# A change to a kernel

A Trainium2 kernel in raw Bass. Each change is traced through the code before it is run; then its result is given, and at the end why.

## The inputs

From the reference program:

~~~python
kernel_name = 'mk_adaln_ffn_d2_seqx_r8_36c87a'
~~~

The reference program's inputs, by name, type and shape:

~~~text
x: float32 [128, 32, 256]
itok_B_0_7: int32 [128]
L0_cond_weights: float32 [8, 32, 32]
L0_ffn_Wg: float32 [256, 4]
L0_ffn_bg: float32 [4]
L0_ffn_W1: float32 [4, 256, 1024]
L0_ffn_W2: float32 [4, 1024, 256]
L1_cond_Wg: float32 [256, 1024]
L1_cond_Wu: float32 [256, 1024]
L1_cond_Wd: float32 [1024, 256]
L1_cond_Ag: float32 [8, 256, 16]
L1_cond_Bg: float32 [8, 16, 1024]
L1_cond_Au: float32 [8, 256, 16]
L1_cond_Bu: float32 [8, 16, 1024]
L1_cond_Ad: float32 [8, 1024, 16]
L1_cond_Bd: float32 [8, 16, 256]
L1_ffn_weight: float32 [256, 256]
L1_ffn_scale_weight: float32 [256]
L1_ffn_bias: float32 [256]
~~~

## The kernel

This version passes the check below. Parts that the changes do not touch are left out, as marked.

~~~python
import concourse.bass as bass
from concourse import mybir
from contextlib import ExitStack
import numpy as np
P = 128
TOK, D, HID = 4096, 256, 1024
G = TOK // P
E, CAP = 4, 1024
Q = CAP // P
KD, KH = D // P, HID // P
BT = 512
GB = BT // P
NB0, NB1 = E * CAP // BT, TOK // BT
NAD = 8
C = 6
SB = BT // 32
# ... lines 17 to 20 left out
RANK = 16
# ... lines 22 to 44 left out
def adaln_moe_lora(nc, A, outT):
# ... lines 46 to 49 left out
    x1_rows = nc.dram_tensor("x1_rows", (TOK + P, D), f32).ap()
    b_rows = nc.dram_tensor("b_rows", (2 * P, ROWB), f32).ap()
    ctx = ExitStack()
    with ctx:
        offset_of = {}
        cursor = [(nc.sbuf_base + 63) // 64 * 64]
        def sb(name, shape, dt):
            t = nc.alloc_sbuf_tensor_at(name, shape, dt, offset=cursor[0])
            offset_of[name] = cursor[0]
            cursor[0] += (int(np.prod(shape[1:])) * (2 if dt == bf16 else 4) + 31) // 32 * 32
            assert cursor[0] <= nc.sbuf_usable_end, (name, cursor[0])
            return t
        def two(name, shape):
            return sb(name + "_hi", shape, f32r), sb(name + "_lo", shape, f32r)
        def sem(name):
            return ctx.enter_context(nc.semaphore(name))
# ... lines 66 to 74 left out
        ident, iota, before, restart = vf["ident"], vf2["iota"], vf2["before"], vf2["restart"]
        cols, out_bias, gate_b, wf_scale = vf2["cols"], vf2["out_bias"], vf2["gate_b"], vf2["scale"]
# ... lines 77 to 81 left out
        ident_r = sb("ident_r", [P, P], f32r)
        warm = sb("warm", [P, 1], f32)
        adapter_mask, sample_at = before, vi["sample"]
# ... lines 85 to 89 left out
        pair_at = sb("pair_at", [P, NB1 * 2], i32)
        b_row_f, b_row = sb("b_row_f", [P, 2, NB1], f32), sb("b_row", [P, NB1], i32)
        x1_row = sb("x1_row", [P, NB1 * GB], i32)
        slot_row = sb("slot_row", [P, E, Q], i32)
        slot_p = sb("slot_p", [P, E, Q], f32)
        layer1_at = cursor[0]
        wg, wu = two("wg", [P, KD, HID]), two("wu", [P, KD, HID])
        wd = two("wd", [P, KH, D])
        a_all = two("a_all", [P, 2 * KD + KH, P])
# ... lines 99 to 103 left out
        cursor[0] = b_at
# ... lines 105 to 111 left out
        cursor[0] = layer1_at
# ... lines 113 to 120 left out
        cursor[0] = work_at
        w1, w2 = two("w1", [P, KD, HID]), two("w2", [P, KH, D])
        w1_raw, w2_raw = sb("w1_raw", [P, KD, HID], f32), sb("w2_raw", [P, KH, D], f32)
        pos_r, pos_q = sb("pos_r", [P, E, G], bf16), sb("pos_q", [P, E, G], bf16)
# ... lines 125 to 132 left out
        xg = sb("xg", [P, GB, D], f32)
# ... lines 134 to 141 left out
        cursor[0] = top_at
        a_pair = [sb(f"a_pair{i}", [P, 2 * KD + KH, 4, 32], f32r) for i in range(2)]
        cursor[0] = work_at
        xT = [sb(f"xT{i}", [P, KD, BT], f32) for i in range(8)]
        cursor[0] = onehot_at
        wdT = sb("wdT", [P, KD, HID], f32)
        assert cursor[0] <= late_at
        cursor[0] = onehot_at
# ... lines 150 to 162 left out
        assert cursor[0] <= late_at
        cursor[0] = hid_at
        bdT = sb("bdT", [P, KD, P], f32)
        wfT = sb("wfT", [P, KD, D], f32)
        wfT_s = sb("wfT_s", [P, KD, D], f32)
# ... lines 168 to 179 left out
        assert cursor[0] <= y_sb_at, (cursor[0], y_sb_at)
        cursor[0] = y_sb_at
        zeros, subj_f = sb("zeros", [P, D], f32), sb("subj_f", [P, G], f32)
        before_b, ones_b = sb("before_b", [P, P], bf16), sb("ones_b", [P, P], bf16)
        score = sb("score", [P, E, G], f32)
        t_eg = [sb(f"t_eg{i}", [P, E, G], f32) for i in range(2)]
        above = sb("above", [P, E, 2, G], bf16)
        incl = sb("incl", [P, E, 2, G], f32)
        prefix = sb("prefix", [P, E, 2, G], f32)
# ... lines 189 to 194 stand in the diff
        x1s = [two(f"x1s{i}", [P, KD, BT]) for i in range(2)]
        ug, uu = ([sb(f"{n}{i}", [P, BT], f32r) for i in range(2)] for n in ("ug", "uu"))
        um, um_hi = [sb(f"um{i}", [P, BT], f32) for i in range(2)], [sb(f"um_hi{i}", [P, BT], f32r) for i in range(2)]
        vm, vm_hi = sb("vm", [P, BT], f32), sb("vm_hi", [P, BT], f32r)
        vs = sb("vs", [P, BT], f32r)
        hid1 = [two(f"hid1_{i}", [P, BT]) for i in range(4)]
        act1 = [sb(f"act1_{i}", [P, BT], f32) for i in range(2)]
        prod = [sb(f"prod{i}", [P, BT], f32) for i in range(2)]
        out_sb = [sb(f"out_sb{i}", [P, KD, BT], f32) for i in range(2)]
        assert cursor[0] <= top_at, (cursor[0], top_at)
        bank = [ctx.enter_context(nc.psum_tensor(f"bank{i}", [P, BT], f32)) for i in range(8)]
        def y_at(b, q):
            if b == NB0 - 1:
                return bank[4 + q][:, 0:D]
            return bank[2 + 2 * (b % 2) + q // 2][:, (q % 2) * D:(q % 2 + 1) * D]
        pack_in, pack2_in = sem("pack_in"), sem("pack2_in")
        xT_in = [sem(f"xT_in{i}") for i in range(8)]
        x_in = [sem(f"x_in{i}") for i in range(8)]
        fold_w_in, raw0_in, raw1_in = sem("fold_w_in"), sem("raw0_in"), sem("raw1_in")
        flat_out = [sem(f"flat_out{i}") for i in range(4)]
        x1_init, spare_out = sem("x1_init"), sem("spare_out")
        zeroed = sem("zeroed")
        z_mm, z_ev, z_tr, z_in, blocks_in = sem("z_mm"), sem("z_ev"), sem("z_tr"), sem("z_in"), sem("blocks_in")
        mix_rows, mixed = sem("mix_rows"), sem("mixed")
        logit_mm, logit_ev, logit_tr = sem("logit_mm"), sem("logit_ev"), sem("logit_tr")
        fold_in, item_mm, item_ev = sem("fold_in"), sem("item_mm"), sem("item_ev")
        ident_in = sem("ident_in")
        hi0, lo0 = sem("hi0"), sem("lo0")
        hi1, lo1 = sem("hi1"), sem("lo1")
        chain = sem("chain")
        asked, counted = sem("asked"), sem("counted")
        ranks_in, ranked = sem("ranks_in"), sem("ranked")
        vals_in = sem("vals_in")
        route_in, route_mm, route_out = sem("route_in"), sem("route_mm"), sem("route_out")
        gathered, scattered = [sem(f"gathered{i}") for i in range(GB)], sem("scattered")
        up0, gelu0, hid0, down0 = sem("up0"), sem("gelu0"), sem("hid0"), sem("down0")
        xsT, xs_hi, xs_lo = sem("xsT"), sem("xs_hi"), sem("xs_lo")
# ... lines 232 to 238 stand in the diff
                                                         sem("phi1"), sem("hid1"), sem("down1"))
        v_mm, v_ev, v_hi, v_lo = sem("v_mm"), sem("v_ev"), sem("v_hi"), sem("v_lo")
        acc1, out_ev = sem("acc1"), sem("out_ev")
        out_done = [sem(f"out_done{i}") for i in range(2)]
        b_out, packed_in, placed, ids_mm, ids_in = (sem("b_out"), sem("packed_in"), sem("placed"), sem("ids_mm"),
                                                    sem("ids_in"))
        b_in = [sem(f"b_in{i}") for i in range(2)]
        a_in = sem("a_in")
        def pieces(t):
            n = max(1, 1024 // t.shape[2])
            return [slice(a, min(a + n, t.shape[1])) for a in range(0, t.shape[1], n)]
        def halves(raw, hi, lo, k, n=BT):
# ... lines 251 to 253 left out
        SPLITS1 = [*(p for r, w in ((wg_raw, wg), (wu_raw, wu)) for k in range(KD) for p in halves(r, *w, k)),
# ... lines 255 to 259 left out
        assert len(SPLITS1) == len(SPLIT_STEPS)
        ITEMS = G + KH // 2 + 1
        ROWS_BEFORE_SPLITS = 22
        ROWS_FIRST = 12
        LAST0 = KH * (NB0 - 1)
        STEPS0 = LAST0 + 2 * KH
        def step0(s):
            part = max(0, (s - LAST0) // KH)
# ... lines 268 to 282 stand in the diff
            to = [queue.value_load(sample_at[0:1, t * SB + i:t * SB + i + 1], min_val=0, max_val=TOK // 32 - 1) for i in mine]
            queue.wait_ge(out_ev, KD * NB1)
            for i, s_ in zip(mine, to):
                queue.dma_start(out_v[:, :, bass.ds(s_, 1), :], out_sb[1][:, :, i * 32:(i + 1) * 32].unsqueeze(2)
                                ).then_inc(out_done[1], 16)
        block = ctx.enter_context(nc.Block())
        @block.sync
        def _(sp):
            xT_v = A["xT"].rearrange("(k p) n -> p k n", p=P)
            x_v = A["x"].rearrange("(g p) d -> p g d", p=P)
            sp.dma_start(pack_i[:, :], A["pack_i"]).then_inc(pack_in, 16)
            sp.dma_start(pack_f[:, :], A["pack_f"]).then_inc(pack_in, 16)
            for i in range(8):
                sp.dma_start(xT[i][:, :, :], xT_v[:, :, i * BT:(i + 1) * BT]).then_inc(xT_in[i], 16)
                if i == 0:
                    sp.dma_start(pack_f2[:, :], A["pack_f2"]).then_inc(pack2_in, 16)
            sp.wait_ge(xT_in[5], 16)
            for i in range(8):
                sp.dma_start(x_sb[:, i * GB:(i + 1) * GB, :], x_v[:, i * GB:(i + 1) * GB, :]).then_inc(x_in[i], 16)
            sp.wait_ge(x_in[5], 16)
            for dst, src in ((wfT, A["wfT"]), (wdT, A["wdT"]), (bdT, A["bdT"])):
                sp.dma_start(dst[:, :, :], src.rearrange("(k p) n -> p k n", p=P)).then_inc(fold_w_in, 16)
            def load_expert(e, done):
                sp.dma_start(w1_raw[:, :, :], A["L0_ffn_W1"][e].rearrange("(k p) n -> p k n", p=P)).then_inc(done, 16)
                sp.dma_start(w2_raw[:, :, :], A["L0_ffn_W2"][e].rearrange("(k p) n -> p k n", p=P)).then_inc(done, 16)
            sp.wait_ge(x_in[7], 16)
            load_expert(0, raw0_in)
            sp.wait_ge(zeroed, 2)
            for rows in (x1_rows, flat_rows):
                sp.dma_start(rows[TOK:TOK + P, :], zeros[:, :]).then_inc(spare_out, 16)
            flat_v = flat_rows[0:TOK].rearrange("(g p) d -> p g d", p=P)
            for i in range(8):
                sp.wait_ge(item_ev, (i + 1) * GB)
                sp.dma_start(flat_v[:, i * GB:(i + 1) * GB, :], flat_st[i % 4][:, :, :]).then_inc(flat_out[i % 4], 16)
            for i in range(4):
                sp.wait_ge(flat_out[i], 32)
            for tile, src in ((wg_raw, A["L1_cond_Wg"]), (wu_raw, A["L1_cond_Wu"]), (a_raw[:, 0:KD, :], A["ag_all"]),
                              (a_raw[:, KD:2 * KD, :], A["au_all"]), (b_raw[:, :, 0:HID], A["bg_all"]),
                              (b_raw[:, :, HID:2 * HID], A["bu_all"]), (a_raw[:, 2 * KD:, :], A["ad_all"])):
                sp.dma_start(tile[:, :, :], src.rearrange("(k p) n -> p k n", p=P)).then_inc(raw1_in, 16)
            for e in range(1, E):
                if e == 1:
                    sp.wait_ge(lo0, 4)
                    sp.wait_ge(gathered[GB - 1], 32)
                else:
                    sp.wait_ge(w1_new, KH * (e - 1))
                    sp.wait_ge(w2_new, KH * (e - 1))
                load_expert(e, raw0_in)
                if e == 1:
                    for i in range(4):
                        r = slice(i * TOK // 4, (i + 1) * TOK // 4)
                        sp.dma_start(x1_rows[r, :], A["x"][r, :]).then_inc(x1_init, 16)
# ... lines 335 to 341 stand in the diff
                    s_ = sp.value_load(sample_at[0:1, t * SB + i:t * SB + i + 1], min_val=0, max_val=TOK // 32 - 1)
                    sp.dma_start(out_v[:, :, bass.ds(s_, 1), :], out_sb[t % 2][:, :, i * 32:(i + 1) * 32].unsqueeze(2)
                                 ).then_inc(out_done[t % 2], 16)
            last_stores(sp, 0)
            sp.wait_ge(out_done[0], 16 * SB * NB1 // 2)
            sp.wait_ge(out_done[1], 16 * SB * NB1 // 2)
        @block.gpsimd
        def _(pool):
# ... lines 350 to 353 left out
            pool.tensor_copy(vals[:, :, :, 0], cols[:, 0:1].unsqueeze(2).to_broadcast([P, E, G]))
            pool.tensor_copy(vals[:, :, :, 1], iota[:, 0:G].unsqueeze(1).to_broadcast([P, E, G]))
            pool.memset(vals[:, :, :, 2], 1.0).then_inc(vals_in, 1)
            pool.wait_ge(fold_w_in, 48)
            pool.tensor_tensor(wfT_s[:, :, :], wfT[:, :, :], wf_scale.unsqueeze(1).to_broadcast([P, KD, D]),
                               ALU.mult).then_inc(fold_in, 1)
            def gather(b):
                e, half = b // 2, b % 2
                pool.wait_ge(route_out, e + 1)
                if b:
                    pool.wait_ge(xsT, KD * b)
                for q in range(GB):
                    pool.indirect_dma_start(
                        out=xg[:, q, :], out_offset=None, in_=flat_rows[:, :],
                        in_offset=bass.IndirectOffsetOnAxis(ap=slot_row[:, e, half * GB + q:half * GB + q + 1], axis=0),
                    ).then_inc(gathered[q], 16)
            def scatter(b):
                e, half = b // 2, b % 2
                if b:
                    pool.wait_ge(scattered, 16 * GB * b)
                for q in range(GB):
                    pool.wait_ge(y_out, GB * b + q + 1)
                    pool.indirect_dma_start(
                        out=x1_rows[:, :],
                        out_offset=bass.IndirectOffsetOnAxis(ap=slot_row[:, e, half * GB + q:half * GB + q + 1], axis=0),
                        in_=y_sb[half][:, q, :], in_offset=None, compute_op=ALU.add).then_inc(scattered, 16)
# ... lines 380 to 383 left out
            for b in range(NB0):
                if b + 1 < NB0:
# ... lines 386 to 389 left out
                    scatter(b - 1)
            def gather_b(t):
                if t >= 2:
                    pool.wait_ge(acc1, t - 1)
                pool.indirect_dma_start(
                    out=b_pair[t % 2][:, :].bitcast(f32), out_offset=None, in_=b_rows[:, :],
                    in_offset=bass.IndirectOffsetOnAxis(ap=b_row[:, t:t + 1], axis=0)).then_inc(b_in[t % 2], 16)
# ... lines 397 to 416 stand in the diff
        @block.scalar
        def _(act):
            act.wait_ge(pack_in, 32)
            act.activation(ident_r[:, :], ident, ACT.Copy).then_inc(ident_in, 1)
            act.wait_ge(zeroed, 2)
            for j in range(4):
                r = slice(32 * j, 32 * j + 32)
                last = act.activation(subj_block[r, :, r], subj_w[r, :, :], ACT.Copy)
            last.then_inc(blocks_in, 1)
            for q in range(4):
                act.wait_ge(z_mm, q + 1)
                act.activation(zT[:, q, :], bank[q][:, 0:2 * P], ACT.Copy).then_inc(z_ev, 1)
            act.wait_ge(mix_rows, 1)
            act.wait_ge(zeroed, 3)
            for j in range(2):
                r = slice(32 * j, 32 * j + 32)
                act.activation(mix[r, :, r], mix_row[r, :, :], ACT.Copy).then_inc(mixed, 1)
            act.wait_ge(logit_mm, 1)
            act.activation(logitT[:, :], bank[6][:, 0:P], ACT.Copy).then_inc(logit_ev, 1)
            for n in range(ITEMS):
                act.wait_ge(item_mm, n + 1)
                src = bank[n % 4]
                if n < G:
                    if n >= 4 * GB and n % GB == 0:
                        act.wait_ge(flat_out[n // GB % 4], 16 * (n // GB // 4))
                    last = act.activation(flat_st[n // GB % 4][:, n % GB, :], src[:, 0:D], ACT.Copy)
                elif n < ITEMS - 1:
                    last = act.activation(raw_wd[:, 2 * (n - G):2 * (n - G) + 2, :],
                                          src[:, :].rearrange("p (a n) -> p a n", a=2), ACT.Copy)
                else:
                    last = act.activation(raw_bd[:, 0, :], src[:, 0:D], ACT.Copy)
                last.then_inc(item_ev, 1)
                if n == ROWS_BEFORE_SPLITS:
                    act.wait_ge(raw0_in, 32)
                    for r, (hi, lo) in ((w1_raw, w1), (w2_raw, w2)):
                        for a in pieces(r):
                            act.activation(hi[:, a, :], r[:, a, :], ACT.Copy).then_inc(hi0, 1)
            act.activation(warm[:, :], cols[:, 0:1], ACT.Gelu)
            def slots_hi(b, k, src):
                act.wait_ge(xsT, KD * b + k + 1)
                act.activation(xs[b % 2][0][:, k, :], src[:, :], ACT.Copy).then_inc(xs_hi, 1)
            def rows_of_y(b, quarters):
                e = b // 2
                if b >= 2 and quarters[0] == 0:
                    act.wait_ge(scattered, 16 * GB * (b - 1))
                for q in quarters:
                    if b == NB0 - 1 and q >= 2:
                        act.wait_ge(down0, STEPS0 - GB + q + 2)
                    elif q == 0:
# ... lines 466 to 471 stand in the diff
                b, h, part, _, n = step0(s)
                act.wait_ge(up0, s + 1)
                if s >= 4:
                    act.wait_ge(down0, s - 3)
                act.activation(hid[s % 4][0][:, n], bank[s % 2][:, n], ACT.Gelu)
                if s >= 2:
                    act.wait_ge(hid0, s - 1)
                act.activation(hf[s % 2][:, n], bank[s % 2][:, n], ACT.Gelu).then_inc(gelu0, 1)
                if s in SPLIT_STEPS:
                    i = SPLIT_STEPS.index(s)
                    if i == 0:
                        act.wait_ge(raw1_in, 112)
# ... lines 484 to 491 stand in the diff
                    if h == 0:
                        act.wait_ge(raw0_in, 32 * (b // 2 + 2))
                    hc = slice(h * P, (h + 1) * P)
                    act.activation(w1[0][:, :, hc], w1_raw[:, :, hc], ACT.Copy).then_inc(nw_hi, 1)
                    if h >= 2:
                        act.wait_ge(down0, s - 1)
                        act.activation(w2[0][:, h - 2, :], w2_raw[:, h - 2, :], ACT.Copy).then_inc(nw_hi, 1)
                if b and b % 2 == 0 and h < 2:
                    act.wait_ge(down0, s - 1)
                    act.activation(w2[0][:, KH - 2 + h, :], w2_raw[:, KH - 2 + h, :], ACT.Copy).then_inc(nw_hi, 1)
# ... lines 502 to 519 stand in the diff
                act.activation(x1s[par][0][:, k, :], bank[7][:, :], ACT.Copy).then_inc(x1_act, 1)
            def steps1(t, par, first, last):
                for h in range(KH):
                    s = KH * t + h
                    act.wait_ge(gate1, s + 1)
                    if not (first and h < 2):
                        act.wait_ge(prod1, s - 1)
                    act.activation(act1[h % 2][:, :], bank[h % 2][:, :], ACT.Silu).then_inc(silu1, 1)
                    if h == 2 and not last:
                        adapter_columns(t + 1, 1 - par, (packed_in, 1) if first else (down1, KH * t))
                    if h in (3, 4) and not last:
                        if h == 3 and not first:
# ... lines 532 to 542 stand in the diff
                steps1(2 * i, 0, False, False)
                steps1(2 * i + 1, 1, False, False)
            steps1(NB1 - 2, 0, False, False)
            steps1(NB1 - 1, 1, False, True)
            last_stores(act, 1)
        @block.vector
        def _(dve):
            n_chain = 0
            def link(ins):
                nonlocal n_chain
                n_chain += 1
                ins.then_inc(chain, 1)
                dve.wait_ge(chain, n_chain)
            def over(ap, n):
                return ap.unsqueeze(len(ap.shape)).to_broadcast(list(ap.shape) + [n])
# ... lines 558 to 560 left out
            adapter_of = subj_f[:, :].unsqueeze(1).to_broadcast([P, NAD, G])
            dve.tensor_tensor(subj_mask[:, :, :], adapter_of, over(adapter_id, G), ALU.is_equal)
            dve.tensor_tensor(subj_is[:, :, :], adapter_of, over(adapter_id, G), ALU.is_equal)
            link(dve.memset(mix_row[:, :, :], 0.0))
            for a in range(NAD):
                link(dve.copy_predicated(mix_row[:, :, :], over(subj_is[:, a, :], 32),
                                         subj_w[:, a, :].unsqueeze(1).to_broadcast([P, G, 32])))
            dve.memset(ones_b[:, :], 1.0).then_inc(mix_rows, 1)
            dve.wait_ge(pack2_in, 16)
            def z_masked(q):
                dve.wait_ge(z_tr, q + 1)
                src = bank[4 + q % 2][:, 0:2 * P].rearrange("p (g r) -> p g r", r=32)[:, :, 0:E]
                dve.tensor_tensor(z_own[:, :, q * G:(q + 1) * G].rearrange("p a (g e) -> p a g e", e=E),
                                  src.unsqueeze(1).to_broadcast([P, NAD, 8, E]),
                                  over(subj_mask[:, :, q * 8:(q + 1) * 8], E), ALU.mult).then_inc(z_in, 1)
# ... lines 576 to 676 left out
            dve.tensor_tensor(above[:, :, 1, :], score[:, :, :], thr_b, ALU.is_equal).then_inc(ranks_in, 1)
# ... lines 678 to 700 left out
            def route_make(e, part, parts=4):
# ... lines 702 to 707 left out
                dve.tensor_tensor(onehot_r[:, g, :], over(pos_r[:, e, g], P),
                                  iota_b[:, :].unsqueeze(1).to_broadcast([P, n, P]), ALU.is_equal).then_inc(route_in, 1)
# ... lines 710 to 721 left out
            def slots_lo(b, k, src):
                dve.wait_ge(xs_hi, KD * b + k + 1)
                hi, lo = xs[b % 2]
                dve.tensor_tensor(lo[:, k, :], src[:, :], hi[:, k, :].bitcast(f32), ALU.subtract).then_inc(xs_lo, 1)
            n_new = 0
            def new_lo(lo, hi, r, done):
# ... lines 728 to 730 left out
                dve.tensor_tensor(lo, r, hi.bitcast(f32), ALU.subtract).then_inc(done, 1)
# ... lines 732 to 760 left out
            def sample_places():
# ... lines 762 to 767 left out
                link(dve.scalar_tensor_tensor(off_at[:, :], iota[:, 0:NB1], float(NAD * SB), off_at[:, :], ALU.mult, ALU.add))
                link(dve.tensor_tensor(off_at[:, :], off_at[:, :], left_at[:, 1:NB1 + 1], ALU.subtract))
            def sample_goes():
                link(dve.tensor_scalar(below[:, :], left_at[:, :], sample_rank[:, :], None, ALU.is_gt))
                link(dve.tensor_tensor(below[:, 0:NB1], below[:, 0:NB1], below[:, 1:NB1 + 1], ALU.subtract))
# ... lines 773 to 775 left out
                link(dve.tensor_copy(sample_id[:, :], cols[:, 0:1].to_broadcast([P, P])))
                dve.tensor_scalar(goes_is[:, :], iota, goes_to[:, :], None, ALU.is_equal).then_inc(placed, 1)
            def pair_rows():
                link(dve.tensor_tensor(pair_prod[:, :, :], pair_is[:, :, :, :].rearrange("p t i a -> p (t i) a"),
                                       adapter_id.unsqueeze(1).to_broadcast([P, NB1 * 2, NAD]), ALU.mult))
                link(dve.tensor_reduce(pair_id[:, :, :].rearrange("p t i -> p (t i)"), pair_prod[:, :, :], AX.X, ALU.add))
                link(dve.tensor_scalar(pair_at[:, :], pair_id[:, :, :].rearrange("p t i -> p (t i)"), float(RANK), None, ALU.mult))
                link(dve.tensor_tensor(b_row_f[:, 0, :], pair_id[:, :, 1], pair_id[:, :, 0], ALU.subtract))
                link(dve.scalar_tensor_tensor(b_row_f[:, 1, :], b_row_f[:, 0, :], cols[:, 3:4], pair_id[:, :, 0], ALU.mult, ALU.add))
                link(dve.tensor_scalar(b_row[:, :], b_row_f[:, 1, :], float(RANK), cols[:, 5:6], ALU.mult, ALU.add))
                mask_t = adapter_mask[:, :].rearrange("p (t i) -> p t i", t=NB1)
                link(dve.scalar_tensor_tensor(mask_t, iota[:, 0:SB].unsqueeze(1).to_broadcast([P, NB1, SB]), float(NAD),
                                              over(fill8[:, :], SB), ALU.mult, ALU.is_lt))
                dve.tensor_scalar(adapter_mask[:, :], adapter_mask[:, :], cols[:, 4:5], cols[:, 3:4], ALU.mult, ALU.add
                                  ).then_inc(packed_in, 1)
            def sample_rows():
                dve.wait_ge(ids_mm, 1)
                dve.tensor_copy(sample_at[:, :], bank[2][:, 0:P]).then_inc(ids_in, 1)
                for b4 in range(4):
# ... lines 795 to 800 stand in the diff
                for a in pieces(r):
                    n += 1
                    dve.wait_ge(hi0, n)
                    dve.tensor_tensor(lo[:, a, :], r[:, a, :], hi[:, a, :].bitcast(f32), ALU.subtract).then_inc(lo0, 1)
            for k in range(KD):
                slots_lo(0, k, bank[6 + k])
            for s in range(STEPS0):
# ... lines 808 to 810 left out
                dve.tensor_tensor(lo[:, n], hf[s % 2][:, n], hi[:, n].bitcast(f32), ALU.subtract).then_inc(hid0, 1)
                if h in (4, 6) and b + 1 < NB0:
# ... lines 813 to 819 left out
                if s in SPLIT_STEPS:
                    i = SPLIT_STEPS.index(s)
                    dve.wait_ge(hi1, i + 1)
                    dve.tensor_tensor(SPLITS1[i][2], SPLITS1[i][0], SPLITS1[i][1].bitcast(f32), ALU.subtract).then_inc(lo1, 1)
                if b % 2 and b < NB0 - 1:
                    hc = slice(h * P, (h + 1) * P)
                    new_lo(w1[1][:, :, hc], w1[0][:, :, hc], w1_raw[:, :, hc], w1_new)
                    if h >= 2:
                        new_lo(w2[1][:, h - 2, :], w2[0][:, h - 2, :], w2_raw[:, h - 2, :], w2_new)
                if b and b % 2 == 0 and h < 2:
                    new_lo(w2[1][:, KH - 2 + h, :], w2[0][:, KH - 2 + h, :], w2_raw[:, KH - 2 + h, :], w2_new)
# ... lines 831 to 833 left out
                    i = PLAN_STEPS.index(s)
                    choose_pair(i // 2) if i % 2 == 0 else fill_tile(i // 2)
                if s == LAST0:
                    pair_rows()
                if s == LAST0 + 2:
                    sample_places()
                if s == LAST0 + 4:
# ... lines 841 to 846 stand in the diff
                                         src[:, :].rearrange("p (s n) -> p s n", n=32), over(m, 32), ALU.mult)
            def x1_low(par, n, k, src):
                dve.wait_ge(x1_act, n)
                dve.tensor_tensor(x1s[par][1][:, k, :], src, x1s[par][0][:, k, :].bitcast(f32),
                                  ALU.subtract).then_inc(x1_lo, 1)
            def u_parts(t, j, parts, src):
                n = 2 * t + j + 1
# ... lines 854 to 858 left out
                dve.scalar_tensor_tensor(parts[:, :], um_hi[j][:, :].bitcast(f32), cols[:, 6:7], um[j][:, :], ALU.mult, ALU.add
                                         ).then_inc(u_lo, 1)
            def finish_v(t):
# ... lines 862 to 866 left out
                dve.scalar_tensor_tensor(vs[:, :], vm_hi[:, :].bitcast(f32), cols[:, 6:7], vm[:, :], ALU.mult, ALU.add
                                         ).then_inc(v_lo, 1)
            def finish_out(t, par, wait_store, halves=False):
                if wait_store is not None:
                    dve.wait_ge(out_done[par], wait_store)
                for k in range(KD):
                    if halves or k == 0:
                        dve.wait_ge(acc1, t + 1 + k)
                    dve.scalar_tensor_tensor(out_sb[par][:, k, :], bank[4 + k][:, :], out_bias[:, k:k + 1],
                                             x1T[par][:, k, :], ALU.add, ALU.add).then_inc(out_ev, 1)
            def steps1(t, par, pair, first, last):
                for h in range(KH):
                    s = KH * t + h
                    if h == 2 and not first:
                        before_ = pair if par else pair - 1
                        prior = None if isinstance(pair, int) and before_ <= 0 else 16 * SB * before_
                        finish_out(t - 1, 1 - par, prior)
                    if h == 1 and not first:
# ... lines 885 to 887 left out
                    if not (first and h < 2):
# ... lines 889 to 891 left out
                    if not (first and h < 4):
                        dve.wait_ge(down1, s - 3)
                    dve.tensor_copy(hid1[h % 4][0][:, :], prod[h % 2][:, :]).then_inc(phi1, 1)
                    dve.wait_ge(phi1, s + 1)
                    dve.tensor_tensor(hid1[h % 4][1][:, :], prod[h % 2][:, :], hid1[h % 4][0][:, :].bitcast(f32),
                                      ALU.subtract).then_inc(hid1_s, 1)
                    if h in (3, 4) and not last:
                        x1_low(1 - par, KD * (t + 1) + h - 2, h - 3, x1T[1 - par][:, h - 3, :])
                    if h == 5 and not last:
# ... lines 901 to 908 stand in the diff
            steps1(1, 1, 0, False, False)
            with dve.Fori(1, NB1 // 2 - 1) as i:
                steps1(2 * i, 0, i, False, False)
                steps1(2 * i + 1, 1, i, False, False)
            steps1(NB1 - 2, 0, NB1 // 2 - 1, False, False)
            steps1(NB1 - 1, 1, NB1 // 2 - 1, False, True)
            finish_v(NB1 - 1)
            finish_out(NB1 - 1, 1, 16 * SB * (NB1 // 2 - 1), halves=True)
        @block.tensor
        def _(pe):
            def product(out, lhs, rhs, start, stop):
                (lh, ll), (rh, rl) = lhs, rhs
                pe.matmul(out, lh, rh, start=start, stop=False, skip_group_check=True)
                pe.matmul(out, lh, rl, start=False, stop=False, skip_group_check=True)
                return pe.matmul(out, ll, rh, start=False, stop=stop, skip_group_check=True)
            def at(parts, *index):
                return tuple(p[index] for p in parts)
            every = slice(None)
# ... lines 927 to 998 left out
            def keep_busy(n, into, parts):
                for _ in range(n):
                    pe.matmul(into[:, :], parts[0][:, 0, 0:P], parts[0][:, 0, 0:BT], start=True, stop=True)
# ... lines 1002 to 1010 left out
            def slots_transposed(b, k, into):
# ... lines 1012 to 1018 left out
                last.then_inc(xsT, 1)
# ... lines 1020 to 1028 left out
            def down(s, split=False):
# ... lines 1030 to 1033 left out
                if b % 2 == 0 and b:
                    pe.wait_ge(w2_new, KH * (b // 2 - 1) + h + 1)
                for i in range(n.stop // P):
                    q = 2 * part + i
                    last = product(y_at(b, q), at(hid[s % 4], every, slice(i * P, (i + 1) * P)), at(w2, every, h, every),
                                   start=h == 0 and (q % 2 == 0 or b == NB0 - 1), stop=h == KH - 1)
                    if split:
                        last.then_inc(down0, 1)
                if not split:
                    last.then_inc(down0, 1)
            for s in range(STEPS0):
# ... lines 1045 to 1049 left out
                if b % 2 == 0 and b:
                    pe.wait_ge(w1_new, KH * (b // 2 - 1) + h + 1)
                for k in range(KD):
                    last = product(bank[s % 2][:, n], at(w1, every, k, slice(h * P, (h + 1) * P)),
                                   at(xs[b % 2], every, k, c), start=k == 0, stop=k == KD - 1)
                last.then_inc(up0, 1)
                if s >= 2:
                    down(s - 2)
                if h in (3, 5) and b + 1 < NB0:
                    slots_transposed(b + 1, (3, 5).index(h), bank[6])
                if h == 6 and b < E - 1:
                    route(b + 1)
                if s == LAST0 + KH - 1:
# ... lines 1063 to 1068 stand in the diff
                pe.wait_ge(x1_in[par], loads)
                pe.wait_ge(*prior)
                for c in range(GB):
                    last = pe.transpose(into[:, c * P:(c + 1) * P].bitcast(f32r), x1_sb[par][:, c, k * P:(k + 1) * P].bitcast(f32r), ident_r[:, :])
                last.then_inc(x1_t, 1)
            def with_pair(out, par, i, rhs, start, stop):
                hi, lo = rhs
                pe.matmul(out[:, :], a_pair[par][:, i, :, :].rearrange("p a r -> p (a r)"), hi, start=start, stop=False,
                          skip_group_check=True)
                return pe.matmul(out[0:96, :], a_pair[par][:, i, 0:3, :].rearrange("p a r -> p (a r)"), lo, start=False, stop=stop,
                                 skip_group_check=True)
            def low_rank(par, i, into):
                for k in range(KD):
                    last = with_pair(into, par, i * KD + k, at(x1s[par], every, k, every), k == 0, k == KD - 1)
                last.then_inc(u_mm, 1)
            def prepare(t, par, pair, h):
                if h == 3:
                    x1_transposed(par, 16 * GB * (pair + par), (u_ev, 2 * t), 0, bank[7])
                if h == 4:
                    x1_transposed(par, 16 * GB * (pair + par), (x1_act, KD * t + 1), 1, bank[7])
                if h == 5:
                    pe.wait_ge(x1_lo, KD * (t + 1))
                    pe.wait_ge(a_in, t + 1)
# ... lines 1092 to 1095 left out
            def base_half(w, par, out, h):
                hc = slice(h * P, (h + 1) * P)
                for k in range(KD):
                    product(out[:, :], at(w, every, k, hc), at(x1s[par], every, k, every), start=k == 0, stop=False)
            def pair_half(par, pair, i, u, out, h, done, u_parts_done):
# ... lines 1101 to 1103 left out
                pe.matmul(out[:, :], b_pair[par][:, i * HID + h * P:i * HID + (h + 1) * P], u[:, :], start=False, stop=True,
                          skip_group_check=True).then_inc(done, 1)
            def down1_(s, h, t, par, first):
# ... lines 1107 to 1110 left out
                for k in range(KD):
                    if h == 0 and not first:
                        pe.wait_ge(out_ev, KD * (t - 1) + k + 1)
                    last = product(bank[4 + k][:, :], at(wd, every, h, slice(k * P, (k + 1) * P)), at(hid1[h % 4], every, every),
                                   start=h == 0, stop=False)
                last.then_inc(down1, 1)
            def finish(t, par, halves=False):
                pe.wait_ge(v_lo, t + 1)
                for k in range(KD):
                    last = pe.matmul(bank[4 + k][:, :], b_pair[par][:, 2 * HID + k * P:2 * HID + (k + 1) * P], vs[:, :],
                                     start=False, stop=True, skip_group_check=True)
                    if halves or k == KD - 1:
                        last.then_inc(acc1, 1)
            def steps1(t, par, pair, first, last):
                for h in range(KH):
                    s = KH * t + h
                    if not (first and h < 2):
                        pe.wait_ge(silu1, s - 1)
                        pe.wait_ge(prod1, s - 1)
                    if not (first and h < 2):
                        base_half(wg, par, bank[h % 2], h)
                    pair_half(par, pair, 0, ug[par], bank[h % 2], h, gate1, 2 * t + 1)
                    if h == 2 and not first:
                        finish(t - 1, 1 - par)
                    if not (first and h < 2):
                        base_half(wu, par, bank[2 + h % 2], h)
                    pair_half(par, pair, 1, uu[par], bank[2 + h % 2], h, up1, 2 * t + 2)
                    if h >= 2:
                        down1_(s - 2, h - 2, t, par, first)
                    elif not first:
                        down1_(s - 2, KH - 2 + h, t - 1, 1 - par, False)
# ... lines 1142 to 1155 stand in the diff
                for i, (w_hi, w_lo) in enumerate((wg, wu)):
                    pe.matmul(bank[2 * i][:, :], w_hi[:, k, hc], x1s[0][0][:, k, :], start=k == 0, stop=False, skip_group_check=True)
                    pe.matmul(bank[2 * i][:, :], w_lo[:, k, hc], x1s[0][0][:, k, :], start=False, stop=False, skip_group_check=True)
            pe.wait_ge(x1_lo, KD)
            pe.wait_ge(a_in, 1)
            low_rank(0, 0, bank[7])
            low_rank(0, 1, bank[6])
            for i, (w_hi, _) in enumerate((wg, wu)):
                for k in range(KD):
                    pe.matmul(bank[2 * i][:, :], w_hi[:, k, hc], x1s[0][1][:, k, :], start=False, stop=False, skip_group_check=True)
            for i, w in enumerate((wg, wu)):
# ... lines 1167 to 1174 left out
            down1_(KH * NB1 - 2, KH - 2, NB1 - 1, 1, False)
            down1_(KH * NB1 - 1, KH - 1, NB1 - 1, 1, False)
# ... lines 1177 to 1220 left out
~~~

## The check

Each version is built for the chip and then run in the instruction-level simulator with its race detector on. The run must end, and the outputs must be finite and agree with the reference within bounds. A version can fail by a data race, a semaphore race, a deadlock, NaN or inf, wrong values, a read of memory that it has not written, or a refusal by the build. The simulator fills memory that was never written with NaN and refuses most reads of bytes that still belong to an earlier tile. The race detector takes semaphore waits and drains, with what follows from them, as order. Queue order serves between TensorE's matmuls and transposes, except in the row-tile case below; on another engine it does not order a compute instruction's write after an earlier compute instruction's read, whatever the distance. It also counts as data races, when nothing orders them, two engines on one PSUM bank and 32-partition quadrant, reads included; two matmuls from different row tiles of one tiling mode into one bank and quadrant; and two Pool instructions in which different Q7 cores both read or both write the same 16 partitions, the cores being counted from each operand's start partition. A wait on an engine's compute instruction covers its earlier compute instructions. Most reads of SBUF or PSUM bytes last written under another tensor's name are refused, padding included.

## Change 1, to the kernel above

~~~diff
--- before.py
+++ after.py
@@ -189,6 +189,14 @@
         need = sb("need", [P, E], f32)
         pos_i = [sb(f"pos_i{i}", [P, E, G], i32) for i in range(2)]
         assert cursor[0] <= top_at, (cursor[0], top_at)
+        cursor[0] = offset_of["xg"]
+        x1_first, x1T_first = sb("x1_first", [P, GB, D], f32), sb("x1T_first", [P, KD, BT], f32)
+        first_id, slot_f = sb("first_id", [P, SB, 32], f32), sb("slot_f", [P, GB], f32)
+        assert cursor[0] <= offset_of["xs1_hi"]
+        cursor[0] = offset_of["w1_raw"]
+        pick = sb("pick", [P, GB, BT], f32r)
+        y_last = two("y_last", [P, GB, D])
+        assert cursor[0] <= offset_of["pos_r"]
         cursor[0] = work_at
         x1_sb = [sb(f"x1_sb{i}", [P, GB, D], f32) for i in range(2)]
         x1T = [sb(f"x1T{i}", [P, KD, BT], f32) for i in range(2)]
@@ -232,7 +240,8 @@
         y_out = sem("y_out")
         nw_hi, w1_new, w2_new = sem("nw_hi"), sem("w1_new"), sem("w2_new")
         x1_in = [sem(f"x1_in{i}") for i in range(2)]
-        first_in = [sem(f"first_in{q}") for q in range(GB)]
+        first_in, first_ev, pick_in = sem("first_in"), sem("first_ev"), sem("pick_in")
+        y_hi, y_lo, pick_mm, x1_sum = sem("y_hi"), sem("y_lo"), sem("pick_mm"), sem("x1_sum")
         x1_t, x1_act, x1_lo = sem("x1_t"), sem("x1_act"), sem("x1_lo")
         u_mm, u_ev, u_hi, u_lo = sem("u_mm"), sem("u_ev"), sem("u_hi"), sem("u_lo")
         gate1, up1, silu1, prod1, phi1, hid1_s, down1 = (sem("gate1"), sem("up1"), sem("silu1"), sem("prod1"),
@@ -268,15 +277,8 @@
             n = BT // 2 if s >= LAST0 else BT
             return min(s // KH, NB0 - 1), s % KH, part, slice(part * n, (part + 1) * n), slice(0, n)
         PLAN_STEPS = [*range(4 * KH + 2, 5 * KH + 2), *range(6 * KH, 7 * KH)]
-        WAIT_GATHER, WAIT_ROWS, WAIT_PARTS0, WAIT_X1 = 8, 2, 6, 40
+        WAIT_GATHER, WAIT_ROWS, WAIT_PARTS0 = 8, 2, 6
         out_v = outT.rearrange("k p (s n) -> p k s n", n=32)
-        def first_rows(queue, q):
-            x1_v = x1_rows[0:TOK].rearrange("(s n) d -> n s d", n=32)
-            queue.wait_ge(ids_in, 1)
-            first = [queue.value_load(sample_at[0:1, q * 4 + i:q * 4 + i + 1], min_val=0, max_val=TOK // 32 - 1) for i in range(4)]
-            queue.wait_ge(scattered, 16 * GB * NB0)
-            for i, s_ in enumerate(first):
-                queue.dma_start(x1_sb[0][i * 32:(i + 1) * 32, q, :].unsqueeze(1), x1_v[:, bass.ds(s_, 1), :]).then_inc(first_in[q], 16)
         def last_stores(queue, side):
             t = NB1 - 1
             mine = range(side * SB // 2, (side + 1) * SB // 2)
@@ -335,7 +337,6 @@
             sp.wait_ge(lo1, len(SPLITS1))
             for i, part in enumerate(b_all):
                 sp.dma_start(b_rows[i * P:(i + 1) * P, :], part[:, 0, :].bitcast(f32)).then_inc(b_out, 16)
-            first_rows(sp, 0)
             for t in range(NB1 - 1):
                 sp.wait_ge(out_ev, KD * (t + 1))
                 for i in range(SB):
@@ -397,20 +398,26 @@
             def gather_x1(t):
                 if t >= 2:
                     pool.wait_ge(x1_t, KD * (t - 1))
-                for q in range(GB // 2 if t == 0 else 0, GB):
+                for q in range(GB):
                     pool.indirect_dma_start(
                         out=x1_sb[t % 2][:, q, :], out_offset=None, in_=x1_rows[:, :],
                         in_offset=bass.IndirectOffsetOnAxis(ap=x1_row[:, t * GB + q:t * GB + q + 1], axis=0),
-                    ).then_inc(first_in[q] if t == 0 else x1_in[t % 2], 16)
+                    ).then_inc(x1_in[t % 2], 16)
+            pool.wait_ge(ids_in, 5)
+            pool.wait_ge(xsT, KD * NB0)
+            pool.wait_ge(scattered, 16 * GB * (NB0 - 1))
+            for q in range(GB):
+                pool.indirect_dma_start(
+                    out=x1_first[:, q, :], out_offset=None, in_=x1_rows[:, :],
+                    in_offset=bass.IndirectOffsetOnAxis(ap=x1_row[:, q:q + 1], axis=0)).then_inc(first_in, 16)
             pool.wait_ge(b_out, 32)
             pool.wait_ge(packed_in, 1)
             for t in range(2):
                 gather_b(t)
+            pool.wait_ge(first_in, 16 * GB)
             scatter(NB0 - 1)
             pool.wait_ge(scattered, 16 * GB * NB0)
-            pool.wait_ge(ids_in, 5)
-            for t in range(2):
-                gather_x1(t)
+            gather_x1(1)
             for t in range(2, NB1):
                 gather_x1(t)
                 gather_b(t)
@@ -466,6 +473,20 @@
                         act.wait_ge(down0, KH * (b + 1))
                     act.activation(y_sb[b % 2][:, q, :], y_at(b, q), ACT.Copy,
                                    scale=slot_p[:, e, (b % 2) * GB + q:(b % 2) * GB + q + 1]).then_inc(y_out, 1)
+            def last_hi(q):
+                if q >= 2:
+                    act.wait_ge(down0, STEPS0 - GB + q + 2)
+                elif q == 0:
+                    act.wait_ge(down0, KH * NB0)
+                act.activation(y_last[0][:, q, :], y_at(NB0 - 1, q), ACT.Copy,
+                               scale=slot_p[:, E - 1, GB + q:GB + q + 1]).then_inc(y_hi, 1)
+            def adapter_column(t, par, i):
+                at_ = act.value_load(pair_at[0:1, bass.ds(2 * t + i, 1)], min_val=0, max_val=P - RANK)
+                r = slice(i * RANK, (i + 1) * RANK)
+                act.activation(a_pair[par][:, :, 0:3, r],
+                               a_all[0][:, :, bass.ds(at_, RANK)].bitcast(f32).unsqueeze(2).to_broadcast(
+                                   [P, 2 * KD + KH, 3, RANK]), ACT.Copy)
+                return act.activation(a_pair[par][:, :, 3, r], a_all[1][:, :, bass.ds(at_, RANK)].bitcast(f32), ACT.Copy)
             for k in range(KD):
                 slots_hi(0, k, bank[6 + k])
             for s in range(STEPS0):
@@ -484,8 +505,16 @@
                     act.activation(SPLITS1[i][1], SPLITS1[i][0], ACT.Copy).then_inc(hi1, 1)
                 if h == 1 and part:
                     rows_of_y(b, (0, 1))
+                    for q in range(2):
+                        last_hi(q)
                 elif h == 1 and b:
                     rows_of_y(b - 1, range(GB))
+                if s == LAST0 + KH + 3:
+                    act.wait_ge(packed_in, 1)
+                    act.wait_ge(lo1, len(SPLITS1))
+                    adapter_column(0, 0, 0)
+                if s == LAST0 + KH + 5:
+                    adapter_column(0, 0, 1).then_inc(a_in, 1)
                 if h in (4, 6) and b + 1 < NB0:
                     slots_hi(b + 1, (4, 6).index(h), bank[6])
                 if b % 2 and b < NB0 - 1:
@@ -502,18 +531,12 @@
             def adapter_columns(t, par, done):
                 act.wait_ge(*done)
                 for i in range(2):
-                    at_ = act.value_load(pair_at[0:1, bass.ds(2 * t + i, 1)], min_val=0, max_val=P - RANK)
-                    r = slice(i * RANK, (i + 1) * RANK)
-                    act.activation(a_pair[par][:, :, 0:3, r],
-                                   a_all[0][:, :, bass.ds(at_, RANK)].bitcast(f32).unsqueeze(2).to_broadcast(
-                                       [P, 2 * KD + KH, 3, RANK]), ACT.Copy)
-                    last = act.activation(a_pair[par][:, :, 3, r], a_all[1][:, :, bass.ds(at_, RANK)].bitcast(f32), ACT.Copy)
+                    last = adapter_column(t, par, i)
                 last.then_inc(a_in, 1)
-            act.wait_ge(lo1, len(SPLITS1))
-            adapter_columns(0, 0, (packed_in, 1))
+            for q in range(2, GB):
+                last_hi(q)
+            act.wait_ge(y_lo, GB)
             rows_of_y(NB0 - 1, (2, 3))
-            act.activation(warm[:, :], cols[:, 0:1], ACT.Silu)
-            first_rows(act, 1)
             def x1_parts(par, n, k):
                 act.wait_ge(x1_t, n)
                 act.activation(x1T[par][:, k, :], bank[7][:, :], ACT.Copy)
@@ -532,11 +555,9 @@
                             act.wait_ge(out_ev, KD * t)
                         x1_parts(1 - par, KD * (t + 1) + h - 2, h - 3)
             for k in range(KD):
-                act.wait_ge(x1_t, k + 1)
-                act.activation(x1s[0][0][:, k, :], bank[4 + k][:, :], ACT.Copy).then_inc(x1_act, 1)
-            for k in range(KD):
-                act.wait_ge(x1_lo, k + 1)
-                act.activation(x1T[0][:, k, :], bank[4 + k][:, :], ACT.Copy)
+                act.wait_ge(x1_sum, k + 1)
+                act.activation(x1s[0][0][:, k, :], x1T[0][:, k, :], ACT.Copy).then_inc(x1_act, 1)
+            act.activation(warm[:, :], cols[:, 0:1], ACT.Silu)
             steps1(0, 0, True, False)
             steps1(1, 1, False, False)
             with act.Fori(1, NB1 // 2 - 1) as i:
@@ -795,6 +816,18 @@
                     r = slice(32 * b4, 32 * b4 + 32)
                     dve.tensor_scalar(x1_row[r, :], bank[2][r, 0:P].rearrange("p (j b) -> p j b", b=4)[:, :, b4], 32.0,
                                       cols[r, 2:3], ALU.mult, ALU.add).then_inc(ids_in, 1)
+            def first_tokens():
+                dve.wait_ge(ids_in, 5)
+                dve.tensor_copy(slot_f[:, :], slot_row[:, E - 1, GB:2 * GB])
+                link(dve.scalar_tensor_tensor(first_id[:, :, :], over(sample_at[:, 0:SB], 32), 32.0,
+                                              iota[:, 0:32].unsqueeze(1).to_broadcast([P, SB, 32]), ALU.mult, ALU.add))
+            def picked(q):
+                dve.tensor_scalar(pick[:, q, :], first_id[:, :, :].rearrange("p s n -> p (s n)"), slot_f[:, q:q + 1], None,
+                                  ALU.is_equal).then_inc(pick_in, 1)
+            def last_lo(q):
+                dve.wait_ge(y_hi, q + 1)
+                dve.scalar_tensor_tensor(y_last[1][:, q, :], y_at(NB0 - 1, q), slot_p[:, E - 1, GB + q:GB + q + 1],
+                                         y_last[0][:, q, :].bitcast(f32), ALU.mult, ALU.subtract).then_inc(y_lo, 1)
             places(slice(1, E))
             n = 0
             for r, (hi, lo) in ((w1_raw, w1), (w2_raw, w2)):
@@ -841,6 +874,18 @@
                     sample_goes()
                 if s == LAST0 + KH:
                     sample_rows()
+                if s == LAST0 + KH + 1:
+                    first_tokens()
+                if s in (LAST0 + KH + 2, LAST0 + KH + 3):
+                    for q in range(2):
+                        picked(2 * (s - LAST0 - KH - 2) + q)
+                if s == LAST0 + KH + 4:
+                    for q in range(2):
+                        last_lo(q)
+                if s == LAST0 + 2 * KH - 1:
+                    for k in range(KD):
+                        dve.wait_ge(x1_t, k + 1)
+                        dve.tensor_copy(x1T_first[:, k, :], bank[2 + k][:, :]).then_inc(first_ev, 1)
             def masked(dst, src, t):
                 m = adapter_mask[:, bass.ds(t * SB, SB)]
                 return dve.tensor_tensor(dst[:, :].rearrange("p (s n) -> p s n", n=32),
@@ -901,8 +946,13 @@
                         u_parts(t + 1, 0, ug[1 - par], bank[7])
                     if h == 6 and not last:
                         u_parts(t + 1, 1, uu[1 - par], bank[7])
+            for q in range(2, GB):
+                last_lo(q)
             for k in range(KD):
-                x1_low(0, k + 1, k, bank[4 + k][:, :])
+                dve.wait_ge(pick_mm, k + 1)
+                dve.tensor_tensor(x1T[0][:, k, :], bank[2 + k][:, :], x1T_first[:, k, :], ALU.add).then_inc(x1_sum, 1)
+            for k in range(KD):
+                x1_low(0, k + 1, k, x1T[0][:, k, :])
             u_parts(0, 0, ug[0], bank[7])
             u_parts(0, 1, uu[0], bank[6])
             steps1(0, 0, 0, True, False)
@@ -1063,6 +1113,14 @@
                     pe.wait_ge(placed, 1)
                     pe.wait_ge(y_out, GB * (NB0 - 1))
                     pe.matmul(bank[2][:, 0:P], sample_id[:, :], goes_is[:, :], start=True, stop=True).then_inc(ids_mm, 1)
+                if s == LAST0 + 2 * KH - 2:
+                    pe.wait_ge(ids_in, 5)
+                    pe.wait_ge(first_in, 16 * GB)
+                    for k in range(KD):
+                        for c in range(GB):
+                            last = pe.transpose(bank[2 + k][:, c * P:(c + 1) * P].bitcast(f32r),
+                                                x1_first[:, c, k * P:(k + 1) * P].bitcast(f32r), ident_r[:, :])
+                        last.then_inc(x1_t, 1)
             down(STEPS0 - 2)
             down(STEPS0 - 1, split=True)
             def x1_transposed(par, loads, prior, k, into):
@@ -1142,14 +1200,19 @@
                     if not last:
                         prepare(t + 1, 1 - par, pair + par, h)
             pe.wait_ge(lo1, len(SPLITS1))
-            keep_busy(WAIT_X1, bank[0], wg)
-            for c in range(GB):
-                pe.wait_ge(first_in[c], 16 * GB if c < GB // 2 else 16)
-                for k in range(KD):
-                    last = pe.transpose(bank[4 + k][:, c * P:(c + 1) * P].bitcast(f32r),
-                                        x1_sb[0][:, c, k * P:(k + 1) * P].bitcast(f32r), ident_r[:, :])
-                    if c == GB - 1:
-                        last.then_inc(x1_t, 1)
+            def from_last(k):
+                for q in range(GB):
+                    for j in range(2):
+                        q_, j_ = (q, j) if q < 2 else (2 + j, q - 2)
+                        if k == 0:
+                            pe.wait_ge(y_lo if j_ else y_hi, q_ + 1)
+                        last = pe.matmul(bank[2 + k][:, :], y_last[j_][:, q_, k * P:(k + 1) * P], pick[:, q_, :],
+                                         start=q == 0 and j == 0, stop=q == GB - 1 and j == 1, skip_group_check=True)
+                last.then_inc(pick_mm, 1)
+            pe.wait_ge(pick_in, GB)
+            pe.wait_ge(first_ev, KD)
+            for k in range(KD):
+                from_last(k)
             hc = slice(0, P)
             for k in range(KD):
                 pe.wait_ge(x1_act, k + 1)
~~~

### Trace

1. The hunks, in order.
- SBUF: `x1_first`, `x1T_first`, `first_id`, `slot_f` laid over `xg`; `pick`, `y_last` over `w1_raw`.
- Semaphores: `first_in` becomes single; new `first_ev`, `pick_in`, `y_hi`, `y_lo`, `pick_mm`, `x1_sum`.
- `first_rows` and `WAIT_X1` removed; the SP call removed.
- Pool: gather into `x1_first` before `scatter(NB0 - 1)`; `gather_x1(0)` dropped.
- ACT: `last_hi`, `adapter_column`; both called inside the step loop; tail reordered; `x1s[0][0]` now copied from `x1T[0]`.
- DVE: `first_tokens`, `picked`, `last_lo`; copy of banks 2, 3 to `x1T_first`; sum into `x1T[0]`.
- PE: transposes into banks 2, 3; `from_last` into banks 2, 3.

2. Constants. KD = 2, KH = 8, GB = 4, NB0 = 8, LAST0 = 56, STEPS0 = 72. Steps 56–63 are part 0 of b = 7 and steps 64–71 are part 1. `y_at(7, q)` is `bank[4 + q][:, 0:D]`. `down0` counts one per step up to `down(70)` = 71, and the split `down(71)` gives 72 (q = 2) and 73 (q = 3). `last_hi(2)` waits 72 − 4 + 2 + 2 = 72 and `last_hi(3)` waits 73, which match. `last_hi(0)` waits 64, the end of `down(63)`.

3. Space. `pick` is 4·512·4 = 8192 B and `y_last` is 2·4096 = 8192 B. `w1_raw` and `w2_raw` are 8192 B each, so the cursor ends exactly at `pos_r` and the assert holds. Over `xg`: 4096 + 4096 + 2048 + 32 = 10272 B. What lies between `xg` and `xs1_hi` is in lines left out.

4. Banks 4 and 5 at s = 65: can ACT and DVE read one bank together? ACT runs `rows_of_y(7, (0, 1))`, then `last_hi(0)`, `last_hi(1)`. DVE `last_lo(0)` waits `y_hi` ≥ 1, which covers both earlier row copies; ACT is by then only on bank 5. `last_lo(1)` waits `y_hi` ≥ 2, after ACT's last read of bank 5. The two engines never meet on a bank.

5. Banks 6 and 7 in the tail. ACT does `last_hi(2)`, `last_hi(3)`, `act.wait_ge(y_lo, GB)`, then `rows_of_y(7, (2, 3))`. DVE reads bank 6 after `y_hi` ≥ 3 and bank 7 after `y_hi` ≥ 4, and ACT returns to them only after `y_lo` = 4. PE later writes them in `low_rank` after `x1_lo` ≥ 2; that follows `x1_act`, which ACT raises after those row copies. Closed by that chain.

6. Banks 2 and 3. The transposes at s = 70 wait `ids_in` ≥ 5, so the five DVE reads of bank 2 in `sample_rows` are done. ACT's reads of y for b = 6 (banks 2, 3) are covered by PE's earlier `wait_ge(y_out, 28)`. DVE copies after `x1_t` ≥ k + 1, reading bank 2 while PE writes bank 3. `from_last` waits `first_ev` ≥ 2. `pe.matmul(bank[2 * i]...)` rewrites bank 2 after `x1_act` ≥ 1; bank 2 was read by the k = 0 sum, which `x1_sum` ≥ 1 puts before that `x1_act`. Bank 3 is rewritten after `x1_lo` ≥ 2. All ordered.

7. The `x1_rows` gather. It waits `scattered` ≥ 112, and `scatter(7)` waits `first_in` ≥ 64, the full count of four DMAs. `xsT` ≥ 16 frees `xg`. `x1_in[0]` is first waited in `prepare(2, 0, pair=1)` for 64·(1 + 0) = 64, met by `gather_x1(2)` alone, as before. The arithmetic is the rows without block 7, plus block 7's y selected by `pick`, which agrees with the old sum.

8. `x1T[0]` is now written by DVE early, over the region at `work_at` where `w1` lives. PE's `pick_mm` comes after all layer-0 matmuls, and a wait on it covers them. ACT `x1s[0][0]` follows `x1_sum`. No clash with `w1`.

9. `pick` and `y_last` over the raw weights. The last DVE reads of `w2_raw` are `new_lo` at b = 6, h < 2 (s = 48, 49). `y_last_hi`, at `w2_raw`'s start, is written by ACT at s = 65 after `hid0` ≥ 64, which covers those reads. DVE writes `pick` at s = 66, 67 over `w1_raw`, last read by DVE at s ≤ 47; the `link` waits in `pair_rows` at s = 56 cover those reads, and `new_lo` carries ACT's `nw_hi` reads by lines left out.

10. `first_tokens` at s = 65, DVE's neighbours. `dve.wait_ge(ids_in, 5)` covers the `sample_at` write. `dve.tensor_copy(slot_f...)` has no increment of its own, but the next instruction is linked, and a wait on that instruction covers the earlier one, so `picked` reads both `slot_f` and `first_id` in order. Their bytes lie at `xg` + 8192 onward, below `xs1_hi`, so over the tensors after `xg`; the name suggests `xs0`, last read by PE for b = 6 (up matmuls to s = 55). DVE has passed the wait for step 65's `hf`, whose text is left out; ACT's `gelu0` follows `up0` ≥ 66. `x1_first` itself is only 4096 B and stays inside `xg`.

11. `adapter_column(0, 0, ·)` moved to s = 67 and 69: is `a_pair[0]` free? It sits at `cursor[0] = top_at`, a region whose other layer-0 tenants are in lines left out. In the old order ACT wrote it after the loop. The waits `packed_in` ≥ 1 (s = 56) and `lo1` are kept; `SPLIT_STEPS` is left out, and a step ≥ 67 there would hang, which the printed lines do not show. The two calls write disjoint columns `r`. `a_in` rises once, as before.

12. Removed waits. With `first_rows(act, 1)` ACT loses `ids_in` ≥ 1 and `scattered` ≥ 128; SP loses the same. SP and ACT `value_load` of `sample_at` come after `out_ev`, which DVE raises after the `sample_at` write it waited on. Does anything now write bytes that `scatter(7)` still reads? It reads `y_sb[1]`, placed at or near `y_sb_at`. Layer-1 tiles run from `work_at`: `x1_sb` 8192, `x1T` 8192, `x1s` 16384 (to 32768), `ug`/`uu` 8192, `um`/`um_hi` 8192, `vm`, `vm_hi`, `vs` 6144 (55296), `hid1` 16384 (71680), `act1` to 75776, `prod` to 79872, `out_sb` to 88064. Layer-0 tiles: `w1`, `w2` and raws fill 49152, then `pos`, `xg`, `xs`, `hid`, `y_sb`. Previously every tile-0 write followed `scattered` ≥ 128 through `first_in`. Now `um[0..1]` (40960–49152) falls in the raw region with `w2_raw` at 40960, that is over `y_last`; `u_parts` follows `u_mm`, after `from_last`, so that closes. `hid1`, `act1`, `prod` and `out_sb` of tile 0 land above 55296, with no `scattered` wait for `scatter(7)` printed on ACT or DVE. PE first meets it through `x1_in[1]` at h = 3; `act1`, `prod`, `hid1[0]` are written at h = 0. With `xg` near 50–60 KiB, `xs` 16 KiB and `hid`/`hf` after, `y_sb` may start above `prod`, leaving only `out_sb`, whose first write follows PE's wait. The offset of `y_sb` is left out, so the overlap cannot be formed.

13. `rows_of_y(7, (0, 1))` still waits `scattered` ≥ 96 at q = 0, and pool's `scatter(7)` needs `y_out` ≥ 29..32, which ACT gives without pool. No cycle: `y_lo` needs `y_hi` and `down0`, and PE at s = 70 needs `first_in`, which needs only `ids_in`, `xsT` and `scatter(6)`.

14. Weighing. Every printed new access closes on a wait. The riskiest printed one is ACT's reread of banks 6 and 7, closed by `act.wait_ge(y_lo, GB)`; the `x1_rows` read is closed by `pool.wait_ge(first_in, 16 * GB)`. The open risks, the lost `scattered` wait against `y_sb[1]` and the earlier `a_pair` write, rest on offsets left out and would show as a data race. The version is expected to pass.

Verdict before the run: it passes the check (chance of passing: 57 in 100).

### Result

The version passed the check.

## Why change 1 passed

A near version failed with a data race:

~~~text
PsumBankConflict: PSUM bank conflict (core 0): DVE READ(bank6) and the earlier Activation READ(bank6) both use PSUM bank 6, partitions 0-31, and nothing orders them: the earlier instruction is Activation instruction #322 and engine DVE is only synchronized with Activation instructions through #320.
Prior Instruction I-3087 : ACT Activation wait:S[down0]>=72 out=[dt.float32@y_sb1_125_set+512:[[1024, 128], [1, 256]]] in=[dt.float32@bank6_set:[[512, 128], [1, 256]], 0, dt.float32@slot_p_67_set+30:[[32, 128], [1, 1]], 0] func=ActivationFunctionType.Copy  update:S[y_out]++1
[cut]
~~~

From that version to this one:

~~~diff
--- before.py
+++ after.py
@@ -536,4 +536,5 @@
             for q in range(2, GB):
                 last_hi(q)
+            act.wait_ge(y_lo, GB)
             rows_of_y(NB0 - 1, (2, 3))
             def x1_parts(par, n, k):
~~~

The tightest place is the tail on banks 6 and 7. `y_at` puts quarter q of the last block in `bank[4 + q]`, and the change gives it three readers: ACT's `last_hi`, DVE's `last_lo` and ACT's `rows_of_y(NB0 - 1, (2, 3))`. The deciding rule comes from the check and from the Trainium skill, "PSUM — Partial Sum Buffer": two engines may not use one bank and quadrant at once, reads included.

`dve.wait_ge(y_hi, q + 1)` orders `last_lo` only after `last_hi(q)`. `act.wait_ge(y_lo, GB)` holds ACT's rereads until all four DVE reads have finished.

The near version lacks that wait. Its prior instruction I-3087 is the `rows_of_y` copy for q = 2: it waits `down0` ≥ 72 (72 − 4 + 2 + 2), writes `y_sb1` at +512 (2 · 256), and scales by `slot_p` at +30 (3 · 8 + 4 + 2). DVE is synchronized through #320 and the copy is #322, which fits `last_hi(2)`, `last_hi(3)`, then the copy. The DVE reader is cut from the message and is likely `last_lo(2)`.

Before the change this copy needed no such wait, because `last_lo` did not exist. Quarters 0 and 1 need none, because `rows_of_y(b, (0, 1))` precedes `last_hi`. On the chip: not run.

The trace in hindsight. Step 5 decided it by naming `act.wait_ge(y_lo, GB)`.

Step 12 is false in "every tile-0 write followed `scattered` ≥ 128": `gather_b(0)` preceded `scatter(NB0 - 1)`, and `adapter_columns(0, 0, ...)` preceded `first_rows(act, 1)`. Its "`um[0..1]` (40960–49152)" is also off: `um` ends at 45056, and `um_hi` fills the rest.

The `scattered` counts in steps 7, 12 and 13 are false, because they leave out the factor GB = 4. `16 * GB * (NB0 - 1)` is 448, not 112; `16 * GB * NB0` is 512, not 128; and `16 * GB * (b - 1)` at b = 7 is 384, not 96. The order argued from them is unchanged.

Step 11 is false in "a step ≥ 67 there would hang": at s = 67 ACT issues the split's `hi1` before it waits for `lo1`, so by the printed lines only a step above 67 would hang.

Step 13 is false in "which ACT gives without pool": `y_out` 29 waits `scattered` ≥ 384, and 31 and 32 depend on `first_in` ≥ 64 through `down0` and `y_lo`. Pool gives both before `scatter(7)`, so there is still no cycle.

Steps 3, 9, 11 and 12 rested on left-out lines, and step 10 guessed `xs0`. The pass settles the `xs1_hi` assert at the build and, for the simulator only, the early `a_pair[0]` write, `SPLIT_STEPS` and the lost `scattered` ≥ 512 against `y_sb[1]`.

To carry over. When a change adds a second engine as reader of a PSUM bank, list every read of that bank by both engines and check for a wait in each direction: the new reader after the first engine's earlier reads, and the first engine's later rereads after the new reader.
